# A change to a kernel

A Trainium2 kernel in raw Bass. Each change is traced through the code before it is run; then its result is given, and at the end why.

## The inputs

From the reference program:

~~~python
kernel_name = 'mk_adaln_ffn_d4_seqx_r4_4dc4d3'
~~~

The reference program's inputs, by name, type and shape:

~~~text
x: float32 [32, 64, 1024]
cond_512: float32 [32, 128]
L0_cond_weights: float32 [4, 64, 64, 3]
L0_cond_biases: float32 [4, 64]
L0_cond_mod_w: float32 [4, 64, 128]
L0_cond_mod_b: float32 [4, 64]
L0_ffn_weight: float32 [1024, 1024]
L0_ffn_bias: float32 [1024]
L1_cond_weights: float32 [4, 64, 64, 3]
L1_cond_biases: float32 [4, 64]
L1_cond_mod_w: float32 [4, 64, 128]
L1_cond_mod_b: float32 [4, 64]
L1_ffn_base_w: float32 [1024, 1024]
L1_ffn_base_b: float32 [1024]
L1_ffn_A: float32 [64, 1024]
L1_ffn_B: float32 [16, 1024, 64]
L1_ffn_router_w: float32 [16, 1024]
L2_cond_weights: float32 [4, 64, 64, 3]
L2_cond_biases: float32 [4, 64]
L2_cond_mod_w: float32 [4, 64, 128]
L2_cond_mod_b: float32 [4, 64]
L2_ffn_W_base: float32 [1024, 1024]
L2_ffn_b_base: float32 [1024]
L2_ffn_W_router: float32 [8, 1024]
L2_ffn_b_router: float32 [8]
L2_ffn_lora_A: float32 [8, 1024, 16]
L2_ffn_lora_B: float32 [8, 16, 1024]
L3_cond_weights: float32 [4, 64, 64, 3]
L3_cond_biases: float32 [4, 64]
L3_cond_mod_w: float32 [4, 64, 128]
L3_cond_mod_b: float32 [4, 64]
L3_ffn_U1: float32 [1024, 256]
L3_ffn_V1: float32 [256, 5504]
L3_ffn_U2: float32 [2752, 256]
L3_ffn_V2: float32 [256, 1024]
L3_ffn_b1: float32 [5504]
L3_ffn_b2: float32 [1024]
~~~

## The kernel

This version passes the check below. Parts that the changes do not touch are left out, as marked.

~~~python
import itertools
from contextlib import ExitStack
import numpy as np
import concourse.bass as bass
from concourse import mybir
F32 = mybir.dt.float32
F32R = mybir.dt.float32r
BF16 = mybir.dt.bfloat16
I32 = mybir.dt.int32
U32 = mybir.dt.uint32
ALU = mybir.AluOpType
ACT = mybir.ActivationFunctionType
# ... lines 13 to 16 left out
P = 128
B = 32
C = 64
L = 1024
NP = B // 2
KB = L // P
HALF = 512
# ... lines 24 to 29 left out
R1, E1 = 64, 16
R2, E2 = 16, 8
RANK, INTER = 256, 2752
NIB = (INTER + P - 1) // P
LAST_I = INTER - (NIB - 1) * P
SMALL = {1: R1 + E1, 2: E2 + E2 * R2}
PASSES = ((0, 0), (0, 1), (1, 0))
# ... lines 37 to 42 stand in the diff
        eng.wait_ge(sem, value)
class Steps:
    def __init__(self, sem):
        self.sem, self.n = sem, 0
    def __call__(self, eng, ins):
        self.n += 1
        ins.then_inc(self.sem, 1)
# ... lines 50 to 52 left out
def outer(t, n):
    return t.unsqueeze(2).broadcast_to([t.shape[0], t.shape[1], n])
# ... lines 55 to 58 left out
def in_planes(t):
    return t.rearrange("p (s m) -> p s m", s=2)
# ... lines 61 to 70 left out
def take_edges(g, XE, p, row, one):
    planes = in_planes(row)
# ... lines 73 to 106 left out
def program(nc, d, xs):
    with ExitStack() as root:
        sems = {}
        def sem(name):
            if name not in sems:
                sems[name] = root.enter_context(nc.semaphore(name))
            return sems[name]
        steps = {n: Steps(sem("steps_" + n)) for n in ("dve", "pool")}
        ps = root.enter_context(nc.psum_tensor("ps", [P, 8, HALF], F32))
# ... lines 116 to 118 left out
        for layer in range(DEPTH):
            with ExitStack() as keep:
                kept = {}
                def keep_sb(name, shape, dt):
                    kept[name] = keep.enter_context(nc.sbuf_tensor(f"{name}_{layer}", shape, dt))
                if layer == 0:
                    keep_sb("H_all", [P, NP, L], F32)
                    keep_sb("wq", [P, KB, L], BF16)
                    keep_sb("hmax", [P, NP], F32)
                    keep_sb("w_inv", [P, 1], F32)
                    keep_sb("xin", [P, 2, L], F32)
                    keep_sb("bias", [P, L], F32)
                    keep_sb("xb", [P, L], F32)
                    prepare(nc, d, xs[0], packs, K, kept, sem, steps, ps)
                if layer == 1:
# ... lines 134 to 139 stand in the diff
                    keep_sb("v1", [P, 2, 2, 2, P], F32)
                    keep_sb("v1_hi", [P, 2, 2, 2, P], F32R)
                    keep_sb("v1_lo", [P, 2, 2, 2, P], F32R)
                    keep_sb("u2", [P, 2, RANK], F32)
                    keep_sb("u2_hi", [P, 2, RANK], F32R)
                    keep_sb("u2_lo", [P, 2, RANK], F32R)
                    keep_sb("b1", [P, 2, 2 * NIB], F32)
                    keep_sb("v2", [P, 2, L], F32)
                    keep_sb("v2_hi", [P, 2, L], F32R)
                    keep_sb("v2_lo", [P, 2, L], F32R)
# ... lines 150 to 164 left out
        def sb(name, shape, dt=F32):
            return ctx.enter_context(nc.sbuf_tensor("p_" + name, shape, dt))
# ... lines 167 to 222 left out
            sp.dma_start(kept["bias"][:, :], d["ffn0_bias"].partition_broadcast(P)).then_inc(sem("l0_bias_loaded"), 16)
# ... lines 224 to 416 left out
def conv_phase(nc, layer, d, x_src, x_dst, pack, K, kept, sem, steps, ps):
    g0 = NP * layer
    n = layer + 1
    r0 = g0 - NP
    lay = f"l{layer}_"
    with_ffn = layer in (1, 2)
    with ExitStack() as ctx:
        def sb(name, shape, dt=F32):
            return ctx.enter_context(nc.sbuf_tensor(lay + name, shape, dt))
        def sb2(name, shape):
            return [sb(name + "_hi", shape, F32R), sb(name + "_lo", shape, F32R)]
# ... lines 428 to 431 left out
        EY = sb("EY", [P, 3, 2, B])
        Xs = sb2("x", [P, 2, HALF + 2])
        Us = sb2("u", [P, 2, HALF + 4])
        Zs = sb2("z", [P, 2, TAPS, C])
        As = [sb("a_hi", [P, 2, 6 * C], F32R), sb("a_lo", [P, 2, 4 * C], F32R)]
        Gs = sb2("g", [P, 2, HALF])
        g_f = sb("g_f", [P, 2, HALF])
        if layer == 0:
            xin, xb = kept["xin"], kept["xb"]
            xb_loaded, xb_ready, xb_stored = sem("l0_xb_loaded"), sem("l0_xb_ready"), sem("l0_xb_stored")
            stage = sb("stage", [P, HALF])
            wamax = sb("wamax", [P, KB])
            wr = sb("wr", [P, 1])
            qv = sb("qv", [P, HALF])
            qm = sb("qm", [P, HALF])
# ... lines 447 to 472 stand in the diff
            logit = sb("logit", [P, E2])
            cum = [sb(f"cum{i}", [P, 4 + E2]) for i in range(4)]
            sup = sb("sup", [P, E2])
            tau = sb("tau", [P, 4])
            gate = sb("gate", [P, E2])
            hg = sb("hg", [P, E2, R2])
            gsp = sb2("gt", [P, P])
            bsp = sb2("b", [P, L])
        with ExitStack() as early:
            def sb_early(name, shape, dt=F32):
                return early.enter_context(nc.sbuf_tensor(lay + name, shape, dt))
# ... lines 484 to 494 left out
        hs = sb("hs", [P, 2, HALF])
        if layer > 0:
            hsp = sb2("h", [P, KB, P])
            VEs = [t[:, :, :].rearrange("p k m -> p (k m)")[:, 0:B * 27] for t in hsp]
        else:
            VEs = [t[:, :] for t in sb2("ve", [P, B * 27])]
        if with_ffn:
            xr = sb("xr", [P, L])
        chunks = []
        if with_ffn:
            w_dram = d["ffn1_w" if layer == 1 else "ffn2_w"].rearrange("(k p) o -> k p o", p=P)
# ... lines 506 to 512 stand in the diff
            u_dram = d["ffn3_u1"].rearrange("(a k p) o -> a p k o", p=P, a=2)
            for a in range(2):
                chunks.append((u_dram[a], [t[:, a * 4:a * 4 + 4, :] for t in u1sp], 4 * RANK))
        counts = (0, KB + 1, KB + 2, 2)
        ch0 = sum(counts[:layer])
# ... lines 518 to 523 left out
        def staged(k):
            src, dst, width = chunks[k]
# ... lines 526 to 531 left out
        def wait_lo(eng, k):
            if k < POOL_CHUNKS:
                eng.wait_ge(lo_by_pool, pool0 + k + 1)
            else:
                eng.wait_ge(lo_by_dve, ch0 - pool0 + k - POOL_CHUNKS + 1)
# ... lines 537 to 554 left out
        side = [sem(f"side{i}" if layer else f"l0_side{i}") if layer or i != 1 else None for i in range(5)]
        side0 = [NP * k for k in ((0, 0, 0, 0), (0, 0, 0, 0), (1, 1, 0, 0), (2, 2, 1, 1))[layer]]
        if layer == 0:
            half_loaded, xe_loaded = sem(lay + "half_loaded"), sem(lay + "xe_loaded")
        else:
            chunk_hi = sem("chunk_hi")
# ... lines 561 to 570 stand in the diff
        @block.sync
        def _(sp):
            def load_next(p, free):
                sp.wait_ge(xl_ready, free)
                (load_planes if layer else load_rows)(sp, xin, x_loaded, x_src, p)
            def load_unbiased(p):
                sp.wait_ge(xb_stored, 16 * p)
                sp.dma_start(xb[:, :], x_src[bass.ds(p * P, P), :]).then_inc(xb_loaded, 16)
            def store_biased(p):
                sp.wait_ge(xb_ready, p + 1)
                sp.dma_start(x_dst[bass.ds(p * P, P), :], xb[:, :]).then_inc(xb_stored, 16)
            def load_chunk(k):
                if k >= SLOTS:
                    wait_lo(sp, k - SLOTS)
                sp.dma_start(staged(k), chunks[k][0]).then_inc(chunk_loaded[k % SLOTS], 16)
            def load_pack():
                sp.dma_start(c_raw[:, :], pack).then_inc(c_loaded, 16)
            def load_residual(p):
                sp.dma_start(xr[:, :], x_src[bass.ds(p * P, P), :]).then_inc(xr_loaded, 16)
            def store(p):
                sp.wait_ge(xo_ready, r0 + p + 1)
                sp.dma_start(x_dst[bass.ds(p * P, P), :], xr[:, :]).then_inc(x_stored, 16)
# ... lines 593 to 599 stand in the diff
            for k in range(min(2, len(chunks))):
                load_chunk(k)
            if layer == 0:
                def load_blocks(a, b):
                    for k in range(a, b):
                        if k >= AHEAD_W:
                            sp.wait_ge(side[0], k - AHEAD_W + 1)
# ... lines 607 to 610 left out
                load_blocks(AHEAD_W, KB)
# ... lines 612 to 623 left out
            def iteration(p, first, ahead):
                if layer == 0:
                    if not first:
                        sp.wait_ge(side[2], p)
                    sp.dma_start(stage[:, :],
                                 d["ffn0_w_halves"][bass.ds(p * P, P), :]).then_inc(half_loaded, 16)
# ... lines 630 to 637 left out
                if with_ffn and not first:
                    sp.wait_ge(x_stored, 16 * (r0 + p))
# ... lines 640 to 661 left out
            if with_ffn:
                store(NP - 1)
                sp.wait_ge(x_stored, 16 * (r0 + NP))
        @block.tensor
        def _(pe):
            def edges_u():
                pe.wait_ge(xe_ready, n)
                k = 0
                for t in range(TAPS):
                    for ws, ms in PASSES:
                        mm = nc.tensor.matmul(
# ... lines 673 to 678 left out
            def edges_p():
                pe.wait_ge(ue_ready, n)
                pe.wait_ge(g_summed, g0 + 1)
                for h in range(2):
                    rows = slice(h * C, h * C + C)
                    k = 0
                    for t in range(TAPS):
                        for ws, ms in PASSES:
                            mm = nc.tensor.matmul(
# ... lines 688 to 692 left out
            def edges_v():
                pe.wait_ge(pe_ready, n)
                for h in range(2):
                    k = 0
                    for t in range(2):
                        for ws, ms in PASSES:
                            mm = nc.tensor.matmul(
# ... lines 700 to 705 left out
            def edges_y():
                pe.wait_ge(ve_ready, n)
                k = 0
                for t in range(4):
                    for ws, ms in PASSES:
                        moving = VEs[ms].rearrange("p (b s k) -> p s k b", s=3, k=9)[:, :, t:t + 3:2, :]
                        mm = nc.tensor.matmul(
# ... lines 713 to 720 left out
            def conv0_half(p, h):
# ... lines 722 to 724 left out
                for t in range(2):
                    for ws, ms in PASSES:
                        mm = nc.tensor.matmul(ps[:, h, :], c_part[ws][:, B0 + t * P:B0 + (t + 1) * P],
                                              Xs[ms][:, h, t:t + HALF], start=(k == 0), stop=(k == 5))
                        k += 1
                mm.then_inc(c0_done, 1)
            def weights_a(p):
# ... lines 732 to 734 left out
                for t in range(2):
                    for ws, ms in PASSES:
                        mm = nc.tensor.matmul(
# ... lines 738 to 741 left out
                mm.then_inc(a_done, 1)
            def weights_g(p):
                pe.wait_ge(al_ready, 2 * (g0 + p) + 2)
                if with_ffn and not (isinstance(p, int) and p < 2):
                    pe.wait_ge(xo_ready, r0 + p - 1)
                for h in range(2):
                    k = 0
                    for ws, ms in PASSES:
                        for b in (0, 2):
# ... lines 751 to 757 left out
                            mm = nc.tensor.matmul(out, weights, moving, start=(k == 0), stop=(k == 5),
                                                  skip_group_check=True)
                            k += 1
                    mm.then_inc(g_done, 1)
# ... lines 762 to 764 left out
            def main_half(p, h):
# ... lines 766 to 772 left out
                for q in range(-1, 3):
                    at = (4 - 2 * q) * C
                    for ws, ms in PASSES:
                        mm = nc.tensor.matmul(ps[:, 3 + h, :], Gs[ws][:, h, at:at + P],
                                              Us[ms][:, h, 1 + q:1 + q + HALF], start=(k == 0), stop=(k == 11))
                        k += 1
                mm.then_inc(m_done, 1)
            def transpose_h(p):
                for h in range(2):
                    pe.wait_ge(hs_patched, 2 * (g0 + p) + h + 1)
                    for k in range(4):
                        mm = nc.tensor.transpose(ps[:, 3 + h, k * P:(k + 1) * P],
                                                 hs[:, h, k * P:(k + 1) * P], ident[:, :])
                mm.then_inc(t_done, 1)
            def ffn(p, ahead):
                pe.wait_ge(hl_ready, g0 + p + 1)
                if with_ffn and ahead:
                    pe.wait_ge(g_summed, g0 + p + 2)
                first = isinstance(p, int) and p == 0
                if with_ffn and not first:
                    pe.wait_ge(small_read, r0 + p)
                if layer == 3 and not first:
                    pe.wait_ge(side[3], side0[3] + p)
# ... lines 796 to 801 stand in the diff
                    if layer == 3:
                        for ws, ms in PASSES:
                            mm = nc.tensor.matmul(ps[:, 7, 0:RANK], hsp[ws][:, b, :], u1sp[ms][:, b, :],
# ... lines 805 to 811 stand in the diff
                mm.then_inc(small_done, 1)
                if layer == 3:
                    return
                if not first:
                    pe.wait_ge(xo_ready, r0 + p)
                k = 0
                for b in range(KB):
                    if first:
                        wait_lo(pe, b + 1)
                    if layer == 2 and b == 6:
                        pe.wait_ge(side[0], side0[0] + p + 1)
                        nc.tensor.transpose(ps[:, 7, 3 * P:4 * P], hg[:, :, :].rearrange("p e r -> p (e r)"),
                                            ident[:, :]).then_inc(side[1], 1)
                    for ws, ms in PASSES:
# ... lines 826 to 832 stand in the diff
                        wait_lo(pe, KB + 1)
                    pe.wait_ge(side[3], side0[3] + p + 1)
                    for k, (ws, ms) in enumerate(PASSES):
                        for o in range(2):
                            mm = nc.tensor.matmul(ps[:, 5 + o, :], gsp[ws][:, :],
                                                  bsp[ms][:, o * HALF:(o + 1) * HALF],
                                                  start=False, stop=(k == 2))
                mm.then_inc(ffn_done, 1)
            def transpose_p(p):
                pe.wait_ge(side[0], side0[0] + p + 1)
                for r in range(2):
                    mm = nc.tensor.transpose(ps[:, 7, (2 + r) * P:(3 + r) * P], pr[:, r * P:(r + 1) * P], ident[:, :])
                mm.then_inc(side[1], 1)
# ... lines 846 to 852 left out
            def iteration(p, first, ahead):
                if first:
# ... lines 855 to 865 left out
                    else:
                        pe.wait_ge(side[4], 1)
                        nc.tensor.transpose(ps[:, 7, 0:P], qm[:, 0:1].broadcast_to([P, P]),
                                            ident[:, :]).then_inc(side[4], 1)
# ... lines 870 to 889 left out
        def _(act):
# ... lines 891 to 912 left out
            def cross_g(p):
                act.wait_ge(g_done, 2 * (g0 + p) + 2)
                wait_pos(act, gl_ready, g0 + p)
                nc.scalar.activation(g_f[0:C, :, C:HALF], ps[C:P, 5:7, 0:TAPS7], ACT.Copy).then_inc(g_crossed, 1)
                nc.scalar.activation(g_f[C:P, :, 0:TAPS7], ps[0:C, 5:7, C:HALF], ACT.Copy).then_inc(g_crossed, 1)
# ... lines 918 to 920 left out
            def read_h(p, h):
# ... lines 922 to 924 left out
                nc.scalar.activation(hs[:, h, :], ps[:, 3 + h, :], ACT.Identity,
                                     bias=EY[:, 1, 0, bass.ds(h * NP + p, 1)],
                                     scale=dem3e[:, bass.ds(h * NP + p, 1)]).then_inc(hs_ready, 1)
            def split_h(p):
                act.wait_ge(t_done, g0 + p + 1)
                if layer > 0:
                    dst = hsp[0][:, :, :]
                else:
                    dst = kept["H_all"][:, bass.ds(p, 1), :].rearrange("p a (k t) -> p (a k) t", k=KB)
                nc.scalar.activation(dst.rearrange("p k (h c) -> p h k c", h=2),
                                     ps[:, 3:5, :].rearrange("p h (k c) -> p h k c", c=C),
                                     ACT.Copy).then_inc(hh_ready, 1)
            def chunk(k):
# ... lines 938 to 952 stand in the diff
                nc.scalar.activation(kept["pt_hi"][:, :, bass.ds(p * P, P)],
                                     ps[:, 7, 2 * P:4 * P].rearrange("p (r t) -> p r t", r=2),
                                     ACT.Copy).then_inc(side[2], 1)
            def next_weights():
                act.wait_ge(c_loaded, 16 * (layer + 1))
                act.wait_ge(c0_done, 2 * (g0 + NP))
                nc.scalar.activation(c_part[0][:, :], c_raw[:, :], ACT.Copy).then_inc(chi_ready, 1)
            todo = iter(range(len(chunks)))
# ... lines 961 to 974 left out
            def quantise(i):
                act.wait_ge(half_loaded, 16 * (i + 1))
                act.wait_ge(side[3], i + 1)
                nc.scalar.activation(qv[:, :], stage[:, :], ACT.Copy, scale=wr[:, :]).then_inc(side[2], 1)
# ... lines 979 to 1046 left out
        def _(dve):
# ... lines 1048 to 1150 left out
            def wmax(k):
                dve.wait_ge(block_loaded[k % AHEAD_W], 16 * (k // AHEAD_W + 1))
                v.tensor_reduce(wamax[:, k:k + 1], whole_block(k), AX_X, ALU.max,
                                apply_absolute_value=True).then_inc(side[0], 1)
# ... lines 1155 to 1170 left out
            split_g(0)
            some_maxima(1)
            def tail(p):
                def link(j, ins):
                    ins.then_inc(chain, 1)
                    dve.wait_ge(chain, chain_len * p + j + 1)
# ... lines 1177 to 1210 stand in the diff
                                            ps[:, 7, SMALL[2]:2 * SMALL[2]], ALU.add))
                    link(2, v.tensor_tensor(logit[:, :], small[:, 0:E2], router_bias[:, :], ALU.add))
                    carry(0)
                    link(3, v.max(cum[0][:, w], logit[:, :]))
                    for j in range(3):
                        s = 1 << j
                        link(4 + j, v.tensor_tensor(cum[j + 1][:, w], cum[j][:, w],
                                                    cum[j][:, 4 - s:4 - s + E2], ALU.add))
                    link(7, v.tensor_tensor(sup[:, :], cum[0][:, w], rank[:, :], ALU.mult))
                    link(8, v.scalar_tensor_tensor(sup[:, :], sup[:, :], 1.0, cum[3][:, w],
                                                   ALU.add, ALU.is_gt))
                    link(9, v.tensor_reduce(tau[:, 0:1], sup[:, :], AX_X, ALU.add))
                    link(10, v.scalar_tensor_tensor(sup[:, :], rank[:, :], tau[:, 0:1], cum[3][:, w],
# ... lines 1224 to 1229 left out
                    v.tensor_tensor(hg[:, :, :],
                                    small[:, E2:E2 + E2 * R2].rearrange("p (e r) -> p e r", e=E2),
                                    outer(gate[:, :], R2), ALU.mult).then_inc(side[0], 1)
                    dve.wait_ge(side[2], side0[2] + p + 1)
                    v.tensor_tensor(gsp[1][:, :], ps[:, 7, 3 * P:4 * P], gsp[0][:, :].bitcast(F32),
                                    ALU.subtract).then_inc(side[3], 1)
                    dve.wait_ge(side[3], side0[3] + p + 1)
                    v.tensor_copy(tau[:, 0:1], tau[:, 0:1]).then_inc(small_read, 1)
                if with_ffn:
                    dve.wait_ge(ffn_done, r0 + p + 1)
                    dve.wait_ge(xr_biased, r0 + p + 1)
                    x2 = xr[:, :].rearrange("p (s c m) -> p s c m", s=2, c=2)
                    v.tensor_tensor(x2, ps[:, 5:7, :].rearrange("p c (m s) -> p s c m", s=2), x2, ALU.add).then_inc(xo_ready, 1)
            def tail_p(p):
                dve.wait_ge(side[2], side0[2] + p + 1)
                cols = bass.ds(p * P, P)
                v.tensor_tensor(kept["pt_lo"][:, :, cols],
                                ps[:, 7, 2 * P:4 * P].rearrange("p (r t) -> p r t", r=2),
                                kept["pt_hi"][:, :, cols].bitcast(F32), ALU.subtract).then_inc(side[3], 1)
# ... lines 1249 to 1251 left out
            if layer in (1, 2):
                dve.wait_ge(side[4], 8 * layer * (layer + 1))
            def quantise(i):
                dve.wait_ge(side[2], i + 1)
                v.tensor_scalar(qm[:, :].bitcast(I32), qv[:, :].bitcast(I32), 0x7F800000, None,
                                ALU.bitwise_and).then_inc(chain, 1)
                dve.wait_ge(chain, 3 * i + 1)
                v.tensor_scalar(qm[:, :], qm[:, :], 2.0 ** -6, 1.5 * 2 ** 20, ALU.max,
                                ALU.mult).then_inc(chain, 1)
                dve.wait_ge(chain, 3 * i + 2)
                v.tensor_tensor(qv[:, :], qv[:, :], qm[:, :], ALU.add).then_inc(chain, 1)
                dve.wait_ge(chain, 3 * i + 3)
                dst = kept["wq"][:, :, :].rearrange("p k (o m) -> p (k o) m", o=2)[:, bass.ds(i, 1), :]
                v.tensor_tensor(dst.rearrange("p a m -> p (a m)"), qv[:, :], qm[:, :],
                                ALU.subtract).then_inc(side[3], 1)
            def first_pair():
# ... lines 1268 to 1279 left out
                if layer == 0:
                    dve.wait_ge(side[0], KB)
                    v.tensor_reduce(qm[:, 0:1], wamax[:, :], AX_X, ALU.max).then_inc(side[4], 1)
# ... lines 1283 to 1340 left out
        def _(pool):
# ... lines 1342 to 1361 left out
            def biased(p):
                pool.wait_ge(xb_loaded, 16 * (p + 1))
                g.tensor_tensor(xb[:, :], xb[:, :], kept["bias"][:, :], ALU.add).then_inc(xb_ready, 1)
# ... lines 1365 to 1376 left out
            def patch(p):
                for h in range(2):
                    pool.wait_ge(hs_ready, 2 * (g0 + p) + h + 1)
                    carry_over(g, hs[:, h, :].rearrange("p (a b) -> p a b", b=2)[:, 0:HALF // 2:HALF // 2 - 1, :],
                               EY[:, 0:3:2, :, bass.ds(h * NP + p, 1)].rearrange("p s m a -> p s (m a)"),
                               ones[:, :]).then_inc(hs_patched, 1)
            def iteration(p, first, ahead):
                patch(p)
                if layer == 0:
                    biased(p)
                if with_ffn:
                    pool.wait_ge(xr_loaded, 16 * (r0 + p + 1))
                    g.tensor_tensor(xr[:, :], xr[:, :], bias[:, :], ALU.add).then_inc(xr_biased, 1)
                if layer == 2:
# ... lines 1391 to 1396 stand in the diff
        def sb(name, shape, dt=F32):
            return ctx.enter_context(nc.sbuf_tensor("q_" + name, shape, dt))
        amax = sb("amax", [P, 2])
        inv = sb("inv", [P, 3])
        value = sb("value", [P, 2, L])
        magic = sb("magic", [P, 2, L])
        quant = sb("quant", [P, 2, KB, P], BF16)
        xr = sb("xr", [P, 2, L])
# ... lines 1405 to 1407 left out
        (amax_part, amax_all, inv_ready, value_ready, mask_ready, magic_ready, sum_ready,
         quant_ready, mm_done, xo_ready) = (sem(s) for s in names)
# ... lines 1410 to 1420 left out
        def _(sp):
            def load(p, s):
                sp.dma_start(xr[:, s, :], x_dst[bass.ds(p * P, P), :]).then_inc(xr_loaded[s], 16)
            def store(p, s):
                sp.wait_ge(xo_ready, p + 1)
                sp.dma_start(x_dst[bass.ds(p * P, P), :], xo[:, s, :]).then_inc(stored[s], 16)
# ... lines 1427 to 1439 left out
        def _(pool):
            with pool.Fori(0, NP // 2) as j:
                for s in range(2):
                    pool.wait_ge(xo_ready, 2 * j + s + 1)
# ... lines 1444 to 1501 left out
        def _(pe):
# ... lines 1503 to 1505 left out
            def body(p, s, first):
# ... lines 1507 to 1509 left out
                for k in range(KB):
                    for o in range(2):
                        mm = nc.tensor.matmul(ps[:, 2 * s + o, :], quant[:, s, k, :],
# ... lines 1513 to 1516 left out
def expert_delta(nc, d, x_src, x_dst, K, kept, sem, steps, ps):
    comb, res = kept["comb"], kept["res"]
    with ExitStack() as ctx:
        def sb(name, shape, dt=F32):
            return ctx.enter_context(nc.sbuf_tensor("e_" + name, shape, dt))
# ... lines 1522 to 1526 left out
        xr = sb("xr", [P, 2, L])
        xo = sb("xo", [P, 2, L])
        b_dram = d["ffn1_b"].rearrange("(k p) o -> k p o", p=P)
        (b_hi, b_lo, g_ready, t_done, gh_ready, gl_ready, mm_done, xo_ready, edges_taken) = (
            sem("e_" + s) for s in ("b_hi", "b_lo", "g_ready", "t_done", "gh_ready", "gl_ready",
                                    "mm_done", "xo_ready", "edges_taken"))
# ... lines 1533 to 1538 left out
        def _(sp):
            def load(p, s):
                sp.dma_start(xr[:, s, :], x_src[bass.ds(p * P, P), :]).then_inc(xr_loaded[s], 16)
            def store(p, s):
                sp.wait_ge(xo_ready, p + 1)
                sp.dma_start(x_dst[bass.ds(p * P, P), :], xo[:, s, :]).then_inc(stored[s], 16)
# ... lines 1545 to 1559 left out
        def _(pe):
# ... lines 1561 to 1569 left out
            def product(p, s, first):
                pe.wait_ge(gl_ready, p + 1)
                if not first:
                    pe.wait_ge(xo_ready, p - 1)
                n = 0
                for k in range(KB):
                    if isinstance(p, int) and p == 0:
                        pe.wait_ge(b_lo, k + 1)
                    for ws, ms in PASSES:
                        for o in range(2):
                            mm = nc.tensor.matmul(ps[:, 2 + 2 * s + o, :], gsp[ws][:, s, k, :],
# ... lines 1581 to 1583 left out
                mm.then_inc(mm_done, 1)
# ... lines 1585 to 1598 left out
        def _(act):
# ... lines 1600 to 1605 left out
            def split_b(k):
                nc.scalar.activation(bsp[0][:, k, :], raw(k), ACT.Copy).then_inc(b_hi, 1)
            act.wait_ge(sem("e_b_ahead"), 16 * AHEAD)
            split_b(0)
            hi(0, 0, True)
            for k in range(1, KB):
# ... lines 1612 to 1617 stand in the diff
                hi(2 * j + 1, 1, False)
        @block.vector
        def _(dve):
            v = nc.vector
            def build(p, s, first):
                if not first:
                    dve.wait_ge(t_done, p - 1)
                v.tensor_tensor(G[:, s, :, :],
                                comb[:, bass.ds(p, 1), :].rearrange("p a e -> p e a").broadcast_to([P, E1, R1]),
                                res[:, bass.ds(p, 1), :].broadcast_to([P, E1, R1]), ALU.mult).then_inc(g_ready, 1)
# ... lines 1628 to 1631 left out
            def finish(p, s, first):
# ... lines 1633 to 1637 left out
                v.tensor_tensor(xo[:, s, :].rearrange("p (t c m) -> p t c m", t=2, c=2),
                                ps[:, 2 + 2 * s:4 + 2 * s, :].rearrange("p c (m t) -> p t c m", t=2),
                                xr[:, s, :].rearrange("p (t c m) -> p t c m", t=2, c=2),
                                ALU.add).then_inc(xo_ready, 1)
            build(0, 0, True)
            build(1, 1, True)
            lo(0, 0)
            for k in range(KB):
# ... lines 1646 to 1651 stand in the diff
            finish(0, 0, True)
            build(3, 1, False)
            def turn(j, first):
                lo(2 * j + 1, 1)
                finish(2 * j - 1, 1, first)
                build(2 * j + 2, 0, False)
# ... lines 1658 to 1668 left out
        def _(pool):
            with pool.Fori(0, NP // 2) as j:
                for s in range(2):
                    pool.wait_ge(xo_ready, 2 * j + s + 1)
# ... lines 1673 to 1675 left out
def load_gated(sp, d, kept, loaded, i, s, m):
    v1_dram = d["ffn3_v1"].rearrange("(r p) (g i) -> p r g i", p=P, g=2)
    for r in range(2):
        sp.dma_start(kept["v1"][:, s, r, :, 0:m], v1_dram[:, r, :, bass.ds(i * P, m)]).then_inc(loaded, 16)
    sp.dma_start(kept["u2"][0:m, s, :], d["ffn3_u2"][bass.ds(i * P, m), :]).then_inc(loaded, 16)
def gated_ffn(nc, d, x_src, x_dst, kept, sem, steps, ps):
    pt = [kept["pt_hi"], kept["pt_lo"]]
    T = B * C // 2
    NT = T // P
    with ExitStack() as ctx:
        def sb(name, shape, dt=F32):
            return ctx.enter_context(nc.sbuf_tensor("f_" + name, shape, dt))
# ... lines 1688 to 1690 left out
        bias = sb("bias", [P, L])
# ... lines 1692 to 1695 left out
        xr = sb("xr", [P, NT, L])
# ... lines 1697 to 1719 left out
        def _(sp):
            sp.dma_start(bias_n[:, :], d["ffn3_bias"].partition_broadcast(P)).then_inc(bias_loaded, 16)
# ... lines 1722 to 1742 left out
        def _(pe):
            for half in range(2):
                def gate_up(n, s, g, short):
# ... lines 1746 to 1751 left out
                    for gu in range(2):
                        k = 0
                        for r in range(2):
                            for ws, ms in PASSES:
                                mm = nc.tensor.matmul(ps[0:m, 2 * g + gu, :], v1sp[ws][:, s, r, gu, 0:m],
# ... lines 1757 to 1759 left out
                def project(i, n, s, g, short):
# ... lines 1761 to 1767 left out
                    for r in range(2):
                        for k, (ws, ms) in enumerate(PASSES):
                            mm = nc.tensor.matmul(ps[:, 4 + 2 * g + r, :],
# ... lines 1771 to 1785 left out
                for t in range(NT):
# ... lines 1787 to 1790 left out
                    for r in range(2):
                        for ws, ms in PASSES:
                            for o in range(2):
                                mm = nc.tensor.matmul(ps[:, 4 + 2 * s + o, :], zsp[ws][:, r, t * P:(t + 1) * P],
# ... lines 1795 to 1799 left out
        def _(act):
# ... lines 1801 to 1813 left out
            def silu(i, n, g, m):
                act.wait_ge(gu_done, 2 * n + g + 1)
                nc.scalar.activation(gate[0:m, g, :], ps[0:m, 2 * g, :], ACT.Silu,
                                     bias=b1[0:m, 0, bass.ds(2 * i + g, 1)]).then_inc(silu_ready, 1)
# ... lines 1818 to 1952 left out
def kernel(**inputs):
# ... lines 1954 to 1962 left out
    for i in range(n_buf - 1):
        xs.append(nc.dram_tensor(f"x_{i + 1}", (B * C, L), F32, kind="Internal").ap())
    xs.append(nc.dram_tensor("out", (B * C, L), F32, kind="ExternalOutput").ap())
# ... lines 1966 to 1968 left out
~~~

## The check

Each version is built for the chip and then run in the instruction-level simulator with its race detector on. The run must end, and the outputs must be finite and agree with the reference within bounds. A version can fail by a data race, a semaphore race, a deadlock, NaN or inf, wrong values, a read of memory that it has not written, or a refusal by the build. The simulator fills memory that was never written with NaN and refuses most reads of bytes that still belong to an earlier tile.

## Change 1, to the kernel above

~~~diff
--- before.py
+++ after.py
@@ -37,6 +37,9 @@
 B0, C1, CU, C3, C4, UT, CT = 0, 2 * P, 5 * P, 8 * P, 10 * P, 14 * P, 17 * P
 CW = 19 * P
 TAPS7 = 7 * C
+THIRD = (L + R1 + E1) // 3
+REST = L - 2 * THIRD
+ROUTE_LINKS = 13
 XW, UW, PW = 10, 8, 6
 def wait_pos(eng, sem, value):
     if not isinstance(value, int) or value > 0:
@@ -134,6 +137,11 @@
                     keep_sb("comb", [P, NP, E1], F32)
                     keep_sb("res", [P, NP, R1], F32)
                     keep_sb("b_raw", [P, AHEAD, L], F32)
+                    keep_sb("small", [P, SMALL[1]], F32)
+                    for name, width in (("iota", E1), ("top", 8), ("nmax", 1), ("ex", E1), ("esum", 1), ("prob", E1),
+                                        ("indexf", 2), ("den", 2), ("pick", 2), ("carrier", 3)):
+                        keep_sb(name, [P, width], F32)
+                    keep_sb("index", [P, 8], U32)
                 if layer == 3:
                     keep_sb("pt_hi", [P, 2, B * C], F32R)
                     keep_sb("pt_lo", [P, 2, B * C], F32R)
@@ -447,26 +455,19 @@
         else:
             stage = kept["b_raw"] if layer == 1 else sb("stage", [P, SLOTS, KB * SMALL[2] if layer == 2 else L])
         if with_ffn:
-            carrier = sb("carrier", [P, 3])
             bias = sb("bias", [P, L])
-            wsp = sb2("w", [P, KB, L])
-            both_m = sb("m", [P, KB, 2 * SMALL[layer]], F32R)
-            msp = [both_m[:, :, i * SMALL[layer]:(i + 1) * SMALL[layer]] for i in range(2)]
-            small = sb("small", [P, SMALL[layer]])
+            if layer == 1:
+                wsp = sb2("w", [P, KB, 3 * THIRD])
+                msp = [t[:, :, L:3 * THIRD] for t in wsp]
+            else:
+                carrier = sb("carrier", [P, 3])
+                wsp = sb2("w", [P, KB, L])
+                both_m = sb("m", [P, KB, 2 * SMALL[2]], F32R)
+                msp = [both_m[:, :, i * SMALL[2]:(i + 1) * SMALL[2]] for i in range(2)]
+                small = sb("small", [P, SMALL[2]])
         if layer == 3:
             u1sp = sb2("u1", [P, KB, RANK])
             pr = sb("pr", [P, RANK])
-        if layer == 1:
-            iota = sb("iota", [P, E1])
-            top = sb("top", [P, 8])
-            nmax = sb("nmax", [P, 1])
-            ex = sb("ex", [P, E1])
-            esum = sb("esum", [P, 1])
-            prob = sb("prob", [P, E1])
-            index = sb("index", [P, 8], U32)
-            indexf = sb("indexf", [P, 2])
-            den = sb("den", [P, 2])
-            pick = sb("pick", [P, 2])
         if layer == 2:
             rank = sb("rank", [P, E2])
             router_bias = sb("router_bias", [P, E2])
@@ -506,7 +507,7 @@
             m_dram = d["ffn1_m" if layer == 1 else "ffn2_m"].rearrange("(k p) o -> p k o", p=P)
             chunks.append((m_dram, msp, KB * SMALL[layer]))
             for k in range(KB):
-                chunks.append((w_dram[k], [t[:, k, :] for t in wsp], L))
+                chunks.append((w_dram[k], [t[:, k, 0:L] for t in wsp], L))
         if layer == 2:
             chunks.append((d["ffn2_b"], [t[:, :] for t in bsp], L))
         if layer == 3:
@@ -561,10 +562,12 @@
             lo_by_pool, lo_by_dve = sem("lo_by_pool"), sem("lo_by_dve")
             small_done = sem("small_done")
         if layer < 3:
-            chain, chain_len = sem(lay + "chain"), 13 + layer
+            chain, chain_len = sem(lay + "chain"), 15
         if with_ffn:
             bias_loaded, small_read, ffn_done, xr_loaded, xr_biased, xo_ready, x_stored = (sem(s) for s in (
                 "bias_loaded", "small_read", "ffn_done", "xr_loaded", "xr_biased", "xo_ready", "x_stored"))
+        if layer == 1:
+            x_part = chain
         if layer == 2:
             xe_taken = sem(lay + "xe_taken")
         block = ctx.enter_context(nc.Block())
@@ -593,7 +596,7 @@
             if with_ffn:
                 sp.dma_start(bias_n[:, :], d[f"ffn{layer}_bias"].partition_broadcast(P)).then_inc(bias_loaded, 16)
             if layer == 1:
-                sp.dma_start(iota[:, :], d["count16"].partition_broadcast(P)).then_inc(side[4], 16)
+                sp.dma_start(kept["iota"][:, :], d["count16"].partition_broadcast(P)).then_inc(side[4], 16)
             if layer == 2:
                 sp.dma_start(rank[:, :], d["count8"].partition_broadcast(P)).then_inc(side[4], 16)
                 sp.dma_start(router_bias[:, :], d["ffn2_router_bias"].partition_broadcast(P)).then_inc(side[4], 16)
@@ -796,6 +799,20 @@
                 k = 0
                 if first and layer < 3:
                     wait_lo(pe, 0)
+                if layer == 1:
+                    if not first:
+                        pe.wait_ge(xo_ready, r0 + p)
+                    for b in range(KB):
+                        if first:
+                            wait_lo(pe, b + 1)
+                        for ws, ms in PASSES:
+                            for o in range(3):
+                                mm = nc.tensor.matmul(ps[:, 5 + o, 0:THIRD], hsp[ws][:, b, :],
+                                                      wsp[ms][:, b, o * THIRD:(o + 1) * THIRD],
+                                                      start=(k == 0), stop=(k == 3 * KB - 1))
+                            k += 1
+                    mm.then_inc(ffn_done, 1)
+                    return
                 for b in range(KB):
                     if first and layer == 3 and b % 4 == 0:
                         wait_lo(pe, b // 4)
@@ -805,7 +822,7 @@
                                                   start=(k == 0), stop=(k == 3 * KB - 1))
                             k += 1
                     else:
-                        for ws, m in ((0, 2 * SMALL[layer]), (1, SMALL[layer])):
+                        for ws, m in ((0, 2 * SMALL[2]), (1, SMALL[2])):
                             mm = nc.tensor.matmul(ps[:, 7, 0:m], hsp[ws][:, b, :], both_m[:, b, 0:m],
                                                   start=(k == 0), stop=(k == 2 * KB - 1), skip_group_check=True)
                             k += 1
@@ -826,7 +843,7 @@
                         for o in range(2):
                             mm = nc.tensor.matmul(ps[:, 5 + o, :], hsp[ws][:, b, :],
                                                   wsp[ms][:, b, o * HALF:(o + 1) * HALF],
-                                                  start=(k == 0), stop=(layer == 1 and k == 3 * KB - 1))
+                                                  start=(k == 0), stop=False)
                         k += 1
                 if layer == 2:
                     if first:
@@ -938,15 +955,13 @@
                 act.wait_ge(chunk_loaded[k % SLOTS], 16 * loads_of(k))
                 nc.scalar.activation(chunks[k][1][0], staged(k), ACT.Copy).then_inc(chunk_hi, 1)
             def tail(p):
-                if layer == 1:
-                    act.wait_ge(side[0], side0[0] + p + 1)
-                    nc.scalar.activation(ex[:, :], small[:, R1:R1 + E1], ACT.Exp, bias=nmax[:, :],
-                                         accum_out=esum[:, :]).then_inc(side[1], 1)
+                if layer == 1 and not (isinstance(p, int) and p == 0):
+                    route_exp(nc, act, kept, p - 1, sem)
                 if layer == 2:
                     act.wait_ge(side[1], side0[1] + p + 1)
                     nc.scalar.activation(gsp[0][:, :], ps[:, 7, 3 * P:4 * P], ACT.Copy).then_inc(side[2], 1)
                 if layer == 3:
-                    act.wait_ge(small_done, r0 + p + 1)
+                    act.wait_ge(small_done, r0 - NP + p + 1)
                     nc.scalar.activation(pr[:, :], ps[:, 7, 0:RANK], ACT.Copy).then_inc(side[0], 1)
             def tail_p(p):
                 act.wait_ge(side[1], side0[1] + p + 1)
@@ -1177,34 +1192,23 @@
                 def carry(j):
                     v.memset(carrier[:, j:j + 1], 0.0)
                 if layer == 1:
-                    dve.wait_ge(small_done, r0 + p + 1)
-                    link(0, v.tensor_copy(small[:, :], ps[:, 7, 0:SMALL[1]]))
-                    link(1, v.tensor_tensor(small[:, :], small[:, :],
-                                            ps[:, 7, SMALL[1]:2 * SMALL[1]], ALU.add))
-                    carry(0)
-                    link(2, v.max(top[:, :], small[:, R1:R1 + E1]))
-                    v.tensor_copy(kept["res"][:, bass.ds(p, 1), :], small[:, 0:R1].unsqueeze(1))
-                    v.tensor_scalar(nmax[:, :], top[:, 0:1], -1.0, None, ALU.mult).then_inc(side[0], 1)
-                    dve.wait_ge(side[1], side0[1] + p + 1)
-                    link(3, v.reciprocal(den[:, 0:1], esum[:, :]))
-                    link(4, v.tensor_scalar(prob[:, :], ex[:, :], den[:, 0:1], None, ALU.mult))
-                    carry(1)
-                    link(5, v.max(top[:, :], prob[:, :]))
-                    carry(2)
-                    link(6, v.max_index(index[:, :], top[:, :], prob[:, :]))
-                    link(7, v.tensor_copy(indexf[:, :], index[:, 0:2]))
-                    link(8, v.tensor_tensor(den[:, 1:2], top[:, 0:1], top[:, 1:2], ALU.add))
-                    link(9, v.tensor_scalar(den[:, 1:2], den[:, 1:2], 1e-6, None, ALU.add))
-                    link(10, v.reciprocal(den[:, 1:2], den[:, 1:2]))
-                    link(11, v.tensor_scalar(pick[:, :], top[:, 0:2], den[:, 1:2], 0.5, ALU.mult, ALU.mult))
-                    link(12, v.tensor_scalar(prob[:, :], iota[:, :], indexf[:, 0:1], pick[:, 0:1],
-                                             ALU.is_equal, ALU.mult))
-                    link(13, v.tensor_scalar(ex[:, :], iota[:, :], indexf[:, 1:2], pick[:, 1:2],
-                                             ALU.is_equal, ALU.mult))
-                    v.tensor_tensor(kept["comb"][:, bass.ds(p, 1), :].rearrange("p a e -> p (a e)"),
-                                    prob[:, :], ex[:, :], ALU.add).then_inc(small_read, 1)
+                    if not (isinstance(p, int) and p == 0):
+                        route(nc, dve, kept, p - 1, sem)
+                    dve.wait_ge(ffn_done, r0 + p + 1)
+                    v.tensor_copy(kept["small"][:, :], ps[:, 7, REST:THIRD]).then_inc(small_read, 1)
+                    dve.wait_ge(xr_biased, r0 + p + 1)
+                    planes = in_planes(xr[:, :])
+                    x2 = planes[:, :, 0:THIRD].rearrange("p s (c m) -> p s c m", c=2)
+                    by_rest = planes[:, :, THIRD:HALF]
+                    v.tensor_tensor(x2, ps[:, 5:7, 0:THIRD].rearrange("p c (m s) -> p s c m", s=2), x2,
+                                    ALU.add).then_inc(x_part, 1)
+                    dve.wait_ge(x_part, r0 + p + 1)
+                    dve.wait_ge(small_read, r0 + p + 1)
+                    v.tensor_tensor(by_rest, ps[:, 7, 0:REST].rearrange("p (m s) -> p s m", s=2), by_rest,
+                                    ALU.add).then_inc(xo_ready, 1)
+                    return
                 if layer == 2:
-                    dve.wait_ge(small_done, r0 + p + 1)
+                    dve.wait_ge(small_done, r0 - NP + p + 1)
                     w = slice(4, 4 + E2)
                     link(0, v.tensor_copy(small[:, :], ps[:, 7, 0:SMALL[2]]))
                     link(1, v.tensor_tensor(small[:, :], small[:, :],
@@ -1391,6 +1395,41 @@
                     pool.wait_ge(xo_ready, r0 + p + 1)
                     take_edges(g, XE, p, xr[:, :], ones[:, :]).then_inc(xe_taken, 1)
             over_pairs(pool, iteration)
+def route(nc, dve, kept, p, sem):
+    v = nc.vector
+    links, nmax_ready, ex_ready = sem("r_links"), sem("side0"), sem("side1")
+    iota, top, nmax, ex, esum, prob, index, indexf, den, pick, carrier, small = (kept[k] for k in (
+        "iota", "top", "nmax", "ex", "esum", "prob", "index", "indexf", "den", "pick", "carrier", "small"))
+    def link(j, ins):
+        ins.then_inc(links, 1)
+        dve.wait_ge(links, ROUTE_LINKS * p + j + 1)
+    def carry(j):
+        v.memset(carrier[:, j:j + 1], 0.0)
+    dve.wait_ge(sem("small_read"), p + 1)
+    carry(0)
+    link(0, v.max(top[:, :], small[:, R1:R1 + E1]))
+    v.tensor_copy(kept["res"][:, bass.ds(p, 1), :], small[:, 0:R1].unsqueeze(1))
+    v.tensor_scalar(nmax[:, :], top[:, 0:1], -1.0, None, ALU.mult).then_inc(nmax_ready, 1)
+    dve.wait_ge(ex_ready, p + 1)
+    link(1, v.reciprocal(den[:, 0:1], esum[:, :]))
+    link(2, v.tensor_scalar(prob[:, :], ex[:, :], den[:, 0:1], None, ALU.mult))
+    carry(1)
+    link(3, v.max(top[:, :], prob[:, :]))
+    carry(2)
+    link(4, v.max_index(index[:, :], top[:, :], prob[:, :]))
+    link(5, v.tensor_copy(indexf[:, :], index[:, 0:2]))
+    link(6, v.tensor_tensor(den[:, 1:2], top[:, 0:1], top[:, 1:2], ALU.add))
+    link(7, v.tensor_scalar(den[:, 1:2], den[:, 1:2], 1e-6, None, ALU.add))
+    link(8, v.reciprocal(den[:, 1:2], den[:, 1:2]))
+    link(9, v.tensor_scalar(pick[:, :], top[:, 0:2], den[:, 1:2], 0.5, ALU.mult, ALU.mult))
+    link(10, v.tensor_scalar(prob[:, :], iota[:, :], indexf[:, 0:1], pick[:, 0:1], ALU.is_equal, ALU.mult))
+    link(11, v.tensor_scalar(ex[:, :], iota[:, :], indexf[:, 1:2], pick[:, 1:2], ALU.is_equal, ALU.mult))
+    link(12, v.tensor_tensor(kept["comb"][:, bass.ds(p, 1), :].rearrange("p a e -> p (a e)"),
+                             prob[:, :], ex[:, :], ALU.add))
+def route_exp(nc, act, kept, p, sem):
+    act.wait_ge(sem("side0"), p + 1)
+    nc.scalar.activation(kept["ex"][:, :], kept["small"][:, R1:R1 + E1], ACT.Exp, bias=kept["nmax"][:, :],
+                         accum_out=kept["esum"][:, :]).then_inc(sem("side1"), 1)
 def fp8_ffn(nc, x_dst, K, kept, sem, steps, ps):
     H_all, wq, hmax, w_inv = (kept[n] for n in ("H_all", "wq", "hmax", "w_inv"))
     with ExitStack() as ctx:
@@ -1612,6 +1651,7 @@
                 if k >= AHEAD:
                     act.wait_ge(loaded[k - AHEAD], 16)
                 split_b(k)
+            route_exp(nc, act, kept, NP - 1, sem)
             hi(1, 1, True)
             with act.Fori(1, NP // 2) as j:
                 hi(2 * j, 0, False)
@@ -1646,6 +1686,7 @@
                 dve.wait_ge(b_hi, k + 1)
                 v.tensor_tensor(bsp[1][:, k, :], raw(k), bsp[0][:, k, :].bitcast(F32),
                                 ALU.subtract).then_inc(b_lo, 1)
+            route(nc, dve, kept, NP - 1, sem)
             lo(1, 1)
             build(2, 0, False)
             lo(2, 0)
~~~

### Trace

1. Hunks in order.
- Constants: `THIRD`=(1024+64+16)/3=368, `REST`=1024-736=288, `ROUTE_LINKS`=13.
- Layer-1 `keep_sb`: `small`, `iota`, `top`, `nmax`, `ex`, `esum`, `prob`, `indexf`, `den`, `pick`, `carrier`, `index` now live for the layer.
- `conv_phase` allocations: layer 1 `wsp` becomes [P,8,1104], `msp` its columns 1024:1104. Layer 2 keeps the old set, and the local routing buffers go.
- Chunks: W destinations become `t[:, k, 0:L]`.
- Semaphores: `chain_len`=15, `x_part = chain` in layer 1.
- SP: iota is loaded into `kept["iota"]`.
- PE `ffn`: a layer-1 branch over banks 5, 6, 7 that returns before `small_done`. Layer 2 uses `SMALL[2]` and `stop=False`.
- ACT `tail`: `route_exp(p - 1)`. Layer 3 waits on `small_done` 16 lower.
- DVE `tail`: `route(p - 1)`, a copy into `small`, two residual adds. Layer 2 `small_done` is 16 lower.
- New functions `route` and `route_exp`, and their calls for `NP - 1` in `expert_delta` on ACT and DVE.

2. Column arithmetic. The three products take columns 0:368, 368:736, 736:1104. The third holds W columns 736:1024 (288 of them) and then the 80 columns of `msp`. `ps[:, 7, REST:THIRD]` is 288:368, 80 wide, equal to `SMALL[1]`=64+16. Each output is 368 fp32, 1472 bytes, inside one 2 KiB bank, as the Trainium skill's PSUM page requires of one matmul.
For the residual, W column j belongs to plane s=j%2, place j//2. Places 0:368 split as c=2, m=184 give column 2(184c+m)+s = 368c+2m+s, which is `"p c (m s) -> p s c m"` on banks 5 and 6. Places 368:512 are 144, giving columns 736..1023, which is bank 7, 0:288. Every column is covered once.

3. Are all weights written before PE reads them? In the first trip `wait_lo(pe, 0)` covers the `msp` columns and `wait_lo(pe, b + 1)` the row block b. The low half is the raw value minus the high half, so its completion follows the high half's. Chunk 0's destination is still [P,8,80] with a stride, only with row pitch 1104 instead of 160. The lines of `staged` and of the low split are left out; the logical shape they receive is unchanged.

4. Accumulation. For b=0 and first pass, k=0, so each of three banks gets `start=True`; k rises after the three products, and k=23 gives `stop` on all three. The groups are in separate banks, so no start clears another's bits. The three PASSES give hi·hi, hi·lo, lo·hi, the same terms as the old `both_m` product plus its column add. Only summation order differs.

5. PSUM reuse, the old guard being `small_read` for bank 7. PE at p waits `g_summed` p+2 when ahead (banks 5 and 6 emptied of the next g), `small_read` p, then `xo_ready` p. `xo_ready` is incremented by the add that reads bank 7 last, issued after waits on `x_part` p+1 and `small_read` p+1. At p=1: `xo_ready`≥1 means the copy, both adds and their bank reads are done. At p=15 it is 15. `weights_g(p+1)` waits `xo_ready` p, so it cannot overwrite banks 5 and 6 while iteration p-1 is being added. The outputs of some PE helpers are left out, so any other bank-7 writer is not visible.

6. `x_part` counts on `chain` with r0=0 in layer 1: one increment per trip, wait p+1. Could something else in layer 1 increment it? The removed links waited for exactly 14p+j+1 from zero, so nothing else incremented that semaphore ahead of them. `chain_len` for layer 0 changes from 13 to 15, but its `quantise` uses 3i; layer 2 had 13+2=15 already.

7. Could SP store `xr` half-updated? `store` waits `xo_ready`, incremented only by the second add, and DVE has by then waited for the first add's completion. The wait on `xr_biased` stands before both adds.

8. `small` and the routing scratch across trips. Trip 0: no route, the copy writes `small`, `small_read`=1. Trip 1: `route(0)` waits `small_read` 1, takes the maximum (links 1), copies `res`, writes `nmax` (side0=1), waits side1≥1. ACT `tail(1)` calls `route_exp(0)`, waits side0≥1, reads `small` and `nmax`, writes `ex`, `esum`. Only after side1 does DVE go on, so the later copy into `small` cannot overtake ACT's read.
Can ACT overwrite `ex` while link 12 of the previous route reads it? The next `nmax` increment comes after the wait for link 12; that wait closes it. Links per route: j=0..12, thirteen, matching `ROUTE_LINKS`; trip 15 runs `route(14)`, waiting up to 13·14+13=195. Each dependent pair of DVE instructions (`top` to `nmax`, `prob` to `max`, `index` to `indexf`, `den` to `den`) has a link wait between, which is what the Trainium skill's VectorE page asks for since DRAIN alone makes no read-after-write safe.

9. Deadlock inside a trip? DVE in `tail(p)` first needs ACT's `tail(p)`, as it did before, but no longer needs this trip's PE product ahead of it. ACT needs only DVE's `nmax`. No cycle is added.

10. The last token block. In `expert_delta` DVE does builds 0 and 1, `lo(0, 0)`, all eight b splits, then `route(15)`. ACT does `hi(0, 0)`, all splits, then `route_exp(15)`, and only then `hi(1, 1)`. DVE's loop needs splits that ACT issues before `route_exp`; ACT then waits side0≥16, which DVE reaches after its loop; DVE waits side1≥16, given by ACT. `lo(1, 1)` follows. No crossing. `comb` row 15 is read by `build(15)`, long after link 12's wait. Builds 0 to 3 need rows 0 to 3, done in layer 1.

11. Semaphore totals later. side0 and side1 each end at 16 after `route(15)`, matching layer 2's `side0` of 16. `small_read`: 16 from layer 1, layer 2 starts at r0=16. `small_done`: nothing from layer 1, layer 2 waits 0+p+1, and layer 3 (r0=32) waits 16+p+1 after layer 2's 16. Consistent in all printed waits.

12. Names and space. Layer 1's `carrier` in the nested `carry` is never called there, since the branch uses `route`'s own. `iota` is loaded under side4, waited as 16 by DVE before the loop. `wsp` grows 2·8·80·4=5120 bytes and `both_m` of 5120 bytes leaves, so layer 1 is level; `expert_delta` gains about 620 bytes, its total not formable. Each add has a single PSUM input, and the copy reads PSUM into SBUF, legal for VectorE.

13. Weighing: no printed line leads to a fault. The riskiest new access is ACT's read of the single `small` one trip late, closed by `dve.wait_ge(ex_ready, p + 1)` ahead of the next copy. Residual doubt lies in left-out users of bank 7 and of the removed names. A pass is forecast.

Verdict before the run: it passes the check (chance of passing: 85 in 100).

### Result

The version passed the check. It also gave the right result on a Trainium2 chip.

## Why change 1 passed

A near version deadlocked:

~~~text
DeadlockException: Deadlock detected!
simulate(): machine quiescent with 46 timeline(s) still parked — deadlock:
  core 0 I-4768: parked on SemWait { wait: SyncWait { sync_type: semaphore, id: 192, ant_name: Some("side0"), wait_mode: sem_ge_imm, wait_value: Some(17), wait_reg: None }, receive_overhead_ns: 29 }
  core 0 I-5471: parked on SemWait { wait: SyncWait { sync_type: semaphore, id: 193, ant_name: Some("side1"), wait_mode: sem_ge_imm, wait_value: Some(17), wait_reg: None }, receive_overhead_ns: 8 }
  core 0 I-5781: parked on SemWait { wait: SyncWait { sync_type: semaphore, id: 200, ant_name: Some("small_done"), wait_mode: sem_ge_imm, wait
~~~

From that version to this one:

~~~diff
--- before.py
+++ after.py
@@ -962,5 +962,5 @@
                     nc.scalar.activation(gsp[0][:, :], ps[:, 7, 3 * P:4 * P], ACT.Copy).then_inc(side[2], 1)
                 if layer == 3:
-                    act.wait_ge(small_done, r0 + p + 1)
+                    act.wait_ge(small_done, r0 - NP + p + 1)
                     nc.scalar.activation(pr[:, :], ps[:, 7, 0:RANK], ACT.Copy).then_inc(side[0], 1)
             def tail_p(p):
@@ -1209,5 +1209,5 @@
                     return
                 if layer == 2:
-                    dve.wait_ge(small_done, r0 + p + 1)
+                    dve.wait_ge(small_done, r0 - NP + p + 1)
                     w = slice(4, 4 + E2)
                     link(0, v.tensor_copy(small[:, :], ps[:, 7, 0:SMALL[2]]))
~~~

The place most easily broken is the running count of `small_done`. Layer 1's PE branch now returns after `mm.then_inc(ffn_done, 1)`, so it never reaches `mm.then_inc(small_done, 1)`, and 16 increments that later layers counted on are gone. With g0 = 32, layer 2 has r0 = 16; layer 3 has r0 = 32. The passing version waits for `r0 - NP + p + 1`: 1 to 16 in layer 2 on DVE, 17 to 32 in layer 3 on ACT, exactly what PE supplies.

The near version kept `r0 + p + 1`. In layer 2 at p = 0 DVE asked for 17 while PE had supplied 1. DVE therefore never incremented `side0` from 16 to 17. PE stopped at `pe.wait_ge(side[0], side0[0] + p + 1)` before the transpose that increments `side1`, and ACT stopped at its `side1` wait for 17. The message prints both 17s; its `small_done` value is cut off, likely 17. The rule, from code and message: a `wait_ge` above every reachable increment never passes. Layer 3's uncorrected wait would ask for 33 where 32 is the most; the run stopped earlier, so that is not run separately.

The trace in hindsight. Step 11 decided it: `small_done` gets "nothing from layer 1", so layer 2 needs 0+p+1 and layer 3 16+p+1. The recounts hold: 368 and 288 columns, 13·14+13=195, 5120 bytes each way, 155 words or 620 bytes. No step that decides the outcome is false, but two details slip: step 5 leaves out g0 in the `g_summed` wait, which in layer 1 is `g0 + p + 2`, that is p+18, and step 10 puts `hi(0, 0)` ahead of all splits, although `split_b(0)` is issued before it.

Step 6's claim that nothing else increments `chain` is an inference with some lines left out. Steps 3 and 5 rested partly on left-out lines, the low split and other bank-7 writers. The simulator pass settles those doubts for the check; the chip run gave the right result too. Step 13 named the `small` buffer as riskiest, while the near version shows the shifted count was.

To carry over. When a branch stops incrementing a semaphore that runs on across layers, recount every later absolute wait on it, layer by layer, against the increments that remain.
